# Holding back the sync queue's expert-weight loads until most of the token scatter has landed

A Trainium2 kernel in raw Bass, reviewed for correctness before it was run.

## The reference

~~~python
import numpy as np
import jax
import jax.numpy as jnp
def _softmax(x, axis=-1):
    return jax.nn.softmax(x, axis=axis)
def _gelu(x):
    return jax.nn.gelu(x, approximate=True)
def _silu(x):
    return jax.nn.silu(x)
def _sigmoid(x):
    return jax.nn.sigmoid(x)
def _layernorm(x, axis=-1, eps=1e-05):
    m = jnp.mean(x, axis=axis, keepdims=True)
    v = jnp.var(x, axis=axis, keepdims=True)
    return (x - m) / jnp.sqrt(v + eps)
def _scatter_add(tgt, idx, src, axis=0):
    return tgt.at[idx].add(src)
def _segment_sum(src, seg, n):
    return jax.ops.segment_sum(src, seg, n)
kernel_name = 'mk_flamingo_gated_d1_seqx_r4_4b00b1'
def setup_inputs(seed: int=0):
    np.random.seed(seed)
    _w = jnp.asarray
    def _rec_inputs():
        import jax
        import jax.numpy as jnp
        _rk = jax.random.key(seed)
        x = -0.0002928 + 1 * jax.random.normal(jax.random.fold_in(_rk, 1), (8, 256, 512), jnp.float32)
        _lenS = 256 - jax.random.randint(jax.random.fold_in(_rk, 7), (8,), 0, max(1, 256 // 4) + 1, jnp.int32)
        _lenS2 = 256 - jax.random.randint(jax.random.fold_in(_rk, 8), (8,), 0, max(1, 256 // 4) + 1, jnp.int32)
        fside_S2_0 = -0.00337071 + 1.01897 * jax.random.normal(jax.random.fold_in(_rk, 11), (256,), jnp.float32)
        _ctx_2048P = jax.random.normal(jax.random.fold_in(_rk, 12), (8, 16, 512), jnp.float32)
        _ctx_2048c = jax.random.dirichlet(jax.random.fold_in(_rk, 512), 0.3 * jnp.ones((16,), jnp.float32), (8, 256))
        _ctx_2048t = jnp.einsum('bsk,bkd->bsd', _ctx_2048c, _ctx_2048P)
        _ctx_2048t = _ctx_2048t * jax.lax.rsqrt(jnp.mean(jnp.square(_ctx_2048t)) + 1e-12) * 0.953939
        ctx_2048 = 0.000675642 + 1.00031 * (_ctx_2048t + 0.3 * jax.random.normal(jax.random.fold_in(_rk, 612), (8, 256, 512), jnp.float32))
        _g = jax.random.normal(jax.random.fold_in(_rk, 9001), (2, 1), jnp.float32)
        _g = jnp.sign(_g) * jnp.maximum(jnp.abs(_g), 1.0) + (_g == 0) * 1.0
        g_xattn = _g[0]
        g_ffn = _g[1]
        return (x, fside_S2_0, ctx_2048, g_xattn, g_ffn)
    x, fside_S2_0, ctx_2048, g_xattn, g_ffn = _rec_inputs()
    def _L0_xattn_setup():
        import jax, jax.numpy as jnp
        import numpy as np
        key = jax.random.key(seed)
        ks = jax.random.split(key, 5)
        B, D, L, NH = (2, 256, 512, 8)
        H = D // NH
        return {'v': jax.random.normal(ks[0], (B, D, L), jnp.float32), 'k': jax.random.normal(ks[1], (H, L), jnp.float32) * 0.1, 'bias': jax.random.normal(ks[2], (D,), jnp.float32), 'x1': jax.random.normal(ks[3], (B, D, L), jnp.float32), 'x2': jax.random.normal(ks[4], (B, D, L), jnp.float32), 'num_heads': NH}
    _L0_xattn_all = _L0_xattn_setup()
    _L0_xattn_in = {k: v for k, v in _L0_xattn_all.items() if k in ('k',)}
    del _L0_xattn_all
    def _L0_ffn_setup():
        import jax, jax.numpy as jnp
        import numpy as np
        SEQ, BS, H, I, E = (512, 4, 512, 1024, 8)
        key = jax.random.key(seed)
        ks = jax.random.split(key, 5)
        s = 0.02
        return {'hidden_states': jax.random.normal(ks[0], (SEQ, BS, H), dtype=jnp.float32), 'router_w': jax.random.normal(ks[1], (H, E), dtype=jnp.float32) * s, 'gate_w': jax.random.normal(ks[2], (E, H, I), dtype=jnp.float32) * s, 'up_w': jax.random.normal(ks[3], (E, H, I), dtype=jnp.float32) * s, 'down_w': jax.random.normal(ks[4], (E, I, H), dtype=jnp.float32) * s}
    _L0_ffn_all = _L0_ffn_setup()
    _L0_ffn_in = {k: v for k, v in _L0_ffn_all.items() if k in ('router_w', 'gate_w', 'up_w', 'down_w')}
    del _L0_ffn_all
    return {'x': x, 'fside_S2_0': fside_S2_0, 'ctx_2048': ctx_2048, 'g_xattn': g_xattn, 'g_ffn': g_ffn, 'L0_xattn_k': _L0_xattn_in['k'], 'L0_ffn_router_w': _L0_ffn_in['router_w'], 'L0_ffn_gate_w': _L0_ffn_in['gate_w'], 'L0_ffn_up_w': _L0_ffn_in['up_w'], 'L0_ffn_down_w': _L0_ffn_in['down_w']}
def reference(x, fside_S2_0, ctx_2048, g_xattn, g_ffn, L0_xattn_k, L0_ffn_router_w, L0_ffn_gate_w, L0_ffn_up_w, L0_ffn_down_w):
    import jax
    import jax.numpy as jnp
    def _L0_xattn_ref(v, k, bias, x1, x2, num_heads):
        import jax, jax.numpy as jnp
        import numpy as np
        B, D, L = v.shape
        H = D // num_heads
        fft_size = 2 * L
        vr = v.reshape(B, H, num_heads, L)
        x1r = x1.reshape(B, H, num_heads, L)
        x2r = x2.reshape(B, H, num_heads, L)
        kv = vr[:, :, :, None, :] * x2r[:, :, None, :, :]
        k_f = jnp.fft.rfft(k.astype(jnp.float32), n=fft_size)
        y = jnp.fft.irfft(jnp.fft.rfft(kv, n=fft_size) * k_f[None, :, None, None, :], n=fft_size)[..., :L]
        skip = bias.astype(jnp.float32).reshape(H, num_heads)[None, :, :, None, None]
        y = y + kv * skip
        out = jnp.einsum('bhijl,bhil->bhjl', y, x1r)
        return out.reshape(B, D, L)
    def _L0_ffn_ref(hidden_states, router_w, gate_w, up_w, down_w):
        import jax, jax.numpy as jnp
        import numpy as np
        SEQ, BS, H, I, E = (512, 4, 512, 1024, 8)
        router_logits = jnp.einsum('sbh,he->sbe', hidden_states, router_w)
        routing_indices = jnp.argmax(router_logits, axis=-1)
        routing_weights = jax.nn.sigmoid(jnp.max(router_logits, axis=-1))
        out = jnp.zeros_like(hidden_states)
        for e in range(E):
            mask = (routing_indices == e)[..., None]
            g = jnp.einsum('sbh,hi->sbi', hidden_states, gate_w[e])
            u = jnp.einsum('sbh,hi->sbi', hidden_states, up_w[e])
            y = jnp.einsum('sbi,ih->sbh', jax.nn.silu(g) * u, down_w[e])
            out = out + jnp.where(mask, y, jnp.zeros((), out.dtype))
        return out
    x = x + jnp.tanh(g_xattn[0]) * _L0_xattn_ref(_layernorm(x, axis=-1), L0_xattn_k, fside_S2_0, ctx_2048, ctx_2048, 8)
    x = x + jnp.tanh(g_ffn[0]) * _L0_ffn_ref(_layernorm(x, axis=-1), L0_ffn_router_w, L0_ffn_gate_w, L0_ffn_up_w, L0_ffn_down_w)
    return x
_drawn_inputs = setup_inputs
def setup_inputs(seed=0):
    import zlib
    import numpy as np
    out = dict(_drawn_inputs(seed))
    spreads = {}
    factors = {'L0_ffn_router_w': 4.076,
     'L0_ffn_gate_w': 3.901,
     'L0_ffn_up_w': 3.817,
     'L0_ffn_down_w': 3.818}
    for name, (base, spread) in spreads.items():
        noise = np.random.default_rng([zlib.crc32(name.encode()), seed]).standard_normal(out[name].shape)
        drawn = base * np.exp(spread * noise) if base else spread * noise
        out[name] = jnp.asarray(drawn.astype(out[name].dtype))
    for name, factor in factors.items():
        out[name] = (out[name] * factor).astype(out[name].dtype)
    return out
~~~

## The kernel before

This version passed the check below.

Parts that the change does not touch are left out, as marked.

~~~python
import concourse.bass as bass
from concourse import mybir
from contextlib import ExitStack
def flamingo_layer_kernel(
    nc: bass.Bass,
    x_rows: bass.AP,
    x_back: bass.AP,
    ctx_cols: bass.AP,
    ctx_back: bass.AP,
    skip: bass.AP,
    g_xattn: bass.AP,
    g_ffn: bass.AP,
    k: bass.AP,
    router_w: bass.AP,
    gate_w: bass.AP,
    up_w: bass.AP,
    down_w: bass.AP,
    out: bass.AP,
):
    f32 = mybir.dt.float32
    f32r = mybir.dt.float32r
    i32 = mybir.dt.int32
    bf16 = mybir.dt.bfloat16
    ALU = mybir.AluOpType
    ACT = mybir.ActivationFunctionType
    AX = mybir.AxisListType.X
    P = 128
    G, _, L = x_rows.shape
    H = k.shape[0]
    J = 8
    NB = P // (2 * J)
    LB = L // P
    COL = NB * J * J
    E, _, I = gate_w.shape
    IB = I // P
    TILES = G + E + 1
    G1 = G - 2
    SPARE = 2
    SPACE = G1 + E - 1 + SPARE * E
    FILL = 3
    EPS = 1e-5
    ROWS = G * P
    NOBODY = 2 * ROWS
    KPAD = P + L
    ROW = L + 16
    CH = 4
    CW = LB * I // CH
    MW = CH * CW
    kparts = nc.dram_tensor("kparts", [H, 2, KPAD], f32)
    x2_dram = nc.dram_tensor("x2_dram", [G, P, L], f32)
    sorted_x = nc.dram_tensor("sorted_x", [FILL * (G - 2) * P, ROW], f32)
# ... lines 52 to 193 left out
    with ctx:
        def sem(name):
            return ctx.enter_context(nc.semaphore(name))
        psum = [ctx.enter_context(nc.psum_tensor(f"bank{n}", [P, 512], f32)) for n in range(4)]
        pairs = [ctx.enter_context(nc.psum_tensor(f"pair{n}", [P, 1024], f32)) for n in range(2)]
# ... lines 199 to 265 left out
        s_pos = sem("s_pos")
        s_scat = sem("s_scat")
        s_tab = sem("s_tab")
        s_ln2 = sem("s_ln2")
# ... lines 270 to 296 left out
        GATE, UP, DOWN = range(3)
        ROUTE_STEPS = (4, 17, 21, 24, 37)
# ... lines 299 to 301 left out
        def pick_experts(dve, part, a, b):
            n = 0 if part == 0 else ROUTE_STEPS[1]
            V = nc.vector
# ... lines 305 to 333 left out
        def places_first(dve):
            n = ROUTE_STEPS[0]
            V = nc.vector
# ... lines 337 to 345 left out
                                             ahead[:, :, :], ALU.mult))
            step(dve, n + 6, V.tensor_reduce(tiles_ahead[:, :], past_n[:, :, :], AX, ALU.add))
            step(dve, n + 7, V.tensor_scalar(base_e[:, :], tiles_ahead[:, :], float(P), None, ALU.mult))
            step(dve, n + 8, V.tensor_tensor(mine[:, 0:G1, :], rank_bank.rearrange("p (g e) -> p g e", e=E),
                                             base_e[:, :].unsqueeze(1).broadcast_to(ge), ALU.add))
            step(dve, n + 9, V.tensor_tensor(mine[:, 0:G1, :], mine[:, 0:G1, :], hot[:, 0:G1, :], ALU.mult))
            step(dve, n + 10, V.tensor_reduce(pos_f[:, 0:G1], mine[:, 0:G1, :], AX, ALU.add))
            V.tensor_copy(pos[:, 0:G1], pos_f[:, 0:G1]).then_inc(s_pos, 1)
            step(dve, n + 11, V.tensor_copy(first_n[:, :], total_bank))
            step(dve, n + 12, V.tensor_scalar(first_n[:, 0:1], first_n[:, 0:1], float(P), None, ALU.max))
            step(dve, n + 13, V.tensor_tensor(next_at[:, :], first_n[:, :], base_e[:, :], ALU.add))
        def choose(dve, groups):
            for g in groups:
                nc.vector.tensor_scalar(chosen[:, g, :], count_up[:, :], pos_f[:, g:g + 1], None, ALU.is_equal)\
                    .then_inc(s_choice, 1)
        def places_last(dve):
            n = ROUTE_STEPS[2]
            V = nc.vector
            ge = [P, 2, E]
            dve.wait_ge(s_cnt, 2)
            step(dve, n + 1, V.tensor_tensor(mine[:, G1:G, :], rank_last.rearrange("p (g e) -> p g e", e=E),
                                             next_at[:, :].unsqueeze(1).broadcast_to(ge), ALU.add))
            step(dve, n + 2, V.tensor_tensor(mine[:, G1:G, :], mine[:, G1:G, :], hot[:, G1:G, :], ALU.mult))
            step(dve, n + 3, V.tensor_reduce(pos_f[:, G1:G], mine[:, G1:G, :], AX, ALU.add))
            V.tensor_copy(pos[:, G1:G], pos_f[:, G1:G]).then_inc(s_pos, 1)
        def tile_table(dve):
            n = ROUTE_STEPS[3]
            V = nc.vector
            ee = [P, E, E]
            te = [P, TILES + 2, E]
            step(dve, n + 1, V.tensor_tensor(counts[:, :], total_last, first_n[:, :], ALU.add))
            step(dve, n + 2, V.tensor_tensor(over[:, :, :], counts[:, :].unsqueeze(2).broadcast_to([P, E, G]),
                                             bounds[:, :].unsqueeze(1).broadcast_to([P, E, G]), ALU.is_gt))
            step(dve, n + 3, V.tensor_reduce(n_tiles[:, :], over[:, :, :], AX, ALU.add))
            step(dve, n + 4, V.tensor_scalar(n_tiles[:, :], n_tiles[:, :], 1.0, None, ALU.max))
            ends = n_tiles[:, E - 1:E]
            step(dve, n + 5, V.tensor_scalar(ends, ends, 2.0, None, ALU.max))
            step(dve, n + 6, V.tensor_tensor(past_n[:, :, :], n_tiles[:, :].unsqueeze(1).broadcast_to(ee),
                                             upto[:, :, :], ALU.mult))
            step(dve, n + 7, V.tensor_reduce(end_e[:, :], past_n[:, :, :], AX, ALU.add))
            step(dve, n + 8, V.tensor_tensor(jump[:, :], room[:, :], n_tiles[:, :], ALU.subtract))
            step(dve, n + 9, V.tensor_tensor(past[:, :, :], iota_t[:, :].unsqueeze(2).broadcast_to(te),
                                             end_e[:, :].unsqueeze(1).broadcast_to(te), ALU.is_ge))
            step(dve, n + 10, V.tensor_tensor(leap[:, :, :], past[:, :, :], jump[:, :].unsqueeze(1).broadcast_to(te),
                                             ALU.mult))
            step(dve, n + 11, V.tensor_reduce(at_f[:, :], leap[:, :, :], AX, ALU.add))
            step(dve, n + 12, V.tensor_reduce(tq_f[:, :], past[:, :, :], AX, ALU.add))
            step(dve, n + 13, V.tensor_tensor(at_f[:, :], iota_t[:, :], at_f[:, :], ALU.add))
            V.tensor_scalar(tile_at[:, :], at_f[0:1, :], float(P), None, ALU.mult)
            V.tensor_copy(end_q[:, :], end_e[0:1, :])
            V.tensor_scalar(n_used[:, 0:1], end_e[0:1, E - 1:E], -2.0, None, ALU.add)
            V.tensor_scalar(n_used[:, 1:2], end_e[0:1, E - 1:E], -1.0, None, ALU.add)
            V.tensor_copy(tile_q[:, :], tq_f[0:1, 0:TILES]).then_inc(s_tab, 1)
        def scatter(eng, groups):
            for g in groups:
                nc.gpsimd.indirect_dma_start(
                    out=sorted_x[:, :], out_offset=bass.IndirectOffsetOnAxis(ap=pos[:, g:g + 1], axis=0),
                    in_=xn_rows[:, g * (L + 1):g * (L + 1) + ROW], in_offset=None).then_inc(s_scat, 16)
        def load_matrix(eng, kind, e, before=None, q_before=0):
            for c in range(CH):
                if before is not None:
                    eng.wait_ge(s_ready[before], q_before * CH + (c + 1))
                eng.dma_start(raw_chunk(kind, c), weight_chunk(kind, e, c)).then_inc(s_wraw[c], 16)
        def slot_parts(kind, slot, c):
            if kind == 2:
                return down_hi[:, c * CW:(c + 1) * CW], down_lo[:, c * CW:(c + 1) * CW]
            w = gate if kind == 0 else up
            o = slot * 2 * MW + c * CW
            return w[:, o:o + CW], w[:, o + MW:o + MW + CW]
        def first_raw(kind, c):
            return raw[:, c, :] if kind == GATE else up_raw[c][:, :]
        def first_high_parts(act, kind, chunks):
            for c in chunks:
                act.wait_ge(s_wraw[c] if kind == GATE else s_wup[c], 16)
                nc.scalar.activation(slot_parts(kind, 0, c)[0], first_raw(kind, c), ACT.Copy).then_inc(s_whi, 1)
        def first_low_parts(dve, kind, chunks):
            for c in chunks:
                hi, lo = slot_parts(kind, 0, c)
                dve.wait_ge(s_whi, kind * CH + c + 1)
                nc.vector.tensor_tensor(lo, first_raw(kind, c), hi.bitcast(f32), ALU.subtract)\
                    .then_inc(s_ready[kind], 1)
        gate_bank = pairs[0]
        up_bank = pairs[1]
        x_bank, out_bank = psum[0], psum[1]
        h_bank = psum[2:4]
        s_xs = sem("s_xs")
        s_next = sem("s_next")
        s_held = sem("s_held")
        s_xtr = sem("s_xtr")
        s_xT = sem("s_xT")
        s_xlo = sem("s_xlo")
        s_gate = sem("s_gate")
        s_up = sem("s_up")
        s_down = sem("s_down")
        s_silu = sem("s_silu")
        s_upc = sem("s_upc")
        s_hid = sem("s_hid")
        s_htr = sem("s_htr")
        s_hT = sem("s_hT")
        s_hlo = sem("s_hlo")
        s_ys = sem("s_ys")
        s_ids = sem("s_ids")
        s_clean = sem("s_clean")
        s_x2s = sem("s_x2s")
        s_yadd = sem("s_yadd")
        s_out = sem("s_out")
        s_hid_end = sem("s_hid_end")
        s_hi_end = sem("s_hi_end")
        s_lo_end = sem("s_lo_end")
        s_id_end = sem("s_id_end")
        s_x2s_end = sem("s_x2s_end")
        s_down_end = sem("s_down_end")
        s_ys_end = sem("s_ys_end")
        s_out_end = sem("s_out_end")
        FIRST = 5
        def tiles(eng, body):
            eng.wait_ge(s_tab, 1)
            prior = eng.value_load(n_used[0:1, 0:1], min_val=G - 2, max_val=TILES - 2)
            last = eng.value_load(n_used[0:1, 1:2], min_val=G - 1, max_val=TILES - 1)
            body(0)
            with eng.Fori(1, TILES - 1) as t:
                with eng.If(t < last):
                    body(t)
            return last, prior
        def flat(t):
            return t[:, :, :].rearrange("p b t -> p (b t)")
        with nc.Block() as block:
            @block.sync
            def _(eng):
                def rows(dram, g):
                    return dram[blk(g), :, :].rearrange("o p n -> (o p) n")
                def load_x(g, u, n):
                    wait(eng, s_xn, g - 1)
                    eng.dma_start(x_in[:, u, :], rows(x_back, g)).then_inc(s_x[u], 16)
                def load_cK(g, u):
                    wait(eng, s_kv, 2 * (g - 1))
                    eng.dma_start(cK[:, u, :], rows(ctx_back, g)).then_inc(s_cK[u], 16)
                def load_cT(g, u):
                    wait(eng, s_p, (g - 1) * 2 * LB)
                    wait(eng, s_skp, g - 1)
                    eng.dma_start(cT[:, u, :], rows(ctx_cols, g)).then_inc(s_c[u], 16)
                def load_t(g, u):
                    wait(eng, s_y, g * 2 * LB - 2 * LB)
                    back = bass.AP(kparts, 4 * g * KPAD + 1, [[1, P], [KPAD, 4], [1, L]])
                    eng.dma_start(strip[u][:, :, :].bitcast(f32), back).then_inc(s_t[u], 16)
                def load_t_first():
                    for hh, done in enumerate((s_tfirst, s_t[0])):
                        back = bass.AP(kparts, 2 * hh * KPAD + 1, [[1, P], [KPAD, 2], [1, L]])
                        eng.dma_start(strip[0][:, 2 * hh:2 * hh + 2, :].bitcast(f32), back).then_inc(done, 16)
                def store_x2(g, u):
                    eng.wait_ge(s_x2, g + 1)
                    eng.dma_start(rows(x2_dram, g), x_res[:, u, :]).then_inc(s_x2st[u], 16)
                def fill_rows(g):
                    eng.dma_start(sorted_x[blk(g - 1, FILL * P), :].rearrange("(k p) n -> p k n", p=P),
                                  fill[:, :].unsqueeze(1).broadcast_to([P, FILL, ROW])).then_inc(s_zfill, 16)
                def stage(g, u, n):
                    if known(g, lambda g: g < G - 2):
                        load_x(g + 2, u, n)
                    if known(g, lambda g: 0 < g < G - 1):
                        load_cK(g + 1, 1 - u)
                    if known(g, lambda g: g > 0):
                        load_cT(g, u)
                    if known(g, lambda g: g < G - 1):
                        load_t(g + 1, 1 - u)
                    if known(g, lambda g: g >= 2):
                        store_x2(g - 2, u)
                        eng.wait_ge(s_x2st[u], 16 * n)
                        eng.wait_ge(s_xn2, g - 1)
                    eng.dma_start(x_res[:, u, :], rows(x_rows, g)).then_inc(s_r[u], 16)
                    if known(g, lambda g: 1 <= g < G - 1):
                        fill_rows(g)
                    if isinstance(g, int) and g == G - 1:
                        eng.wait_ge(s_khi, 2 * G)
                        eng.wait_ge(s_klo, 2 * G)
                        eng.wait_ge(s_skip, 2 * G)
                        load_matrix(eng, GATE, 0)
                        eng.wait_ge(s_y, (G - 1) * 2 * LB)
                        eng.wait_ge(s_att, G - 1)
                        eng.wait_ge(s_xn, G)
                        for c in range(CH):
                            eng.dma_start(up_raw[c][:, :], weight_chunk(UP, 0, c)).then_inc(s_wup[c], 16)
                eng.dma_start(k_raw[:, :], k).then_inc(s_kin, 16)
                load_x(0, 0, 0)
                load_cK(0, 0)
                eng.wait_ge(s_const, 1)
                eng.dma_start(kparts[:, :, 0:P], fill[0:H, 0:2 * P].rearrange("h (s n) -> h s n", s=2))\
                   .then_inc(s_kout, 16)
                load_x(1, 1, 0)
                eng.wait_ge(s_khalf, 1)
                eng.dma_start(kparts[:, 0, P:KPAD], k_hi[:, :].bitcast(f32)).then_inc(s_kout, 16)
                eng.wait_ge(s_kpart, 1)
                eng.dma_start(kparts[:, 1, P:KPAD], k_lo[:, :].bitcast(f32)).then_inc(s_kout, 16)
                eng.wait_ge(s_kout, 48)
                load_t_first()
                load_cT(0, 0)
                load_cK(1, 1)
                eng.wait_ge(s_const, 2)
                stages(eng, stage)
                for g in (G - 2, G - 1):
                    store_x2(g, g % 2)
                load_matrix(eng, DOWN, 0, GATE, 0)
                load_matrix(eng, GATE, 1, DOWN, 0)
                load_matrix(eng, UP, 1, GATE, 1)
                def load_three(q, before, q_before):
                    load_matrix(eng, GATE, q + 2, before, q_before)
                    load_matrix(eng, UP, q + 2, GATE, q + 2)
                    load_matrix(eng, DOWN, q + 1, UP, q + 2)
                load_three(0, UP, 1)
                with eng.Fori(1, E - 2) as q:
                    load_three(q, DOWN, q)
                load_matrix(eng, DOWN, E - 1, DOWN, E - 2)
                for u in range(2):
                    eng.wait_ge(s_x2st[u], 16 * (G // 2))
            @block.gpsimd
            def _(eng):
                nc.gpsimd.memset(fill[:, 0:L], 0.0).then_inc(s_const, 1)
                nc.gpsimd.memset(fill[:, L:ROW], float(NOBODY)).then_inc(s_const, 1)
                nc.gpsimd.memset(ident[:, :], 0.0).then_inc(s_const, 1)
                nc.gpsimd.memset(ones[:, :], 1.0).then_inc(s_const, 1)
                nc.gpsimd.memset(ones_b[:, :], 1.0).then_inc(s_const, 1)
                eng.wait_ge(s_const, 5)
                nc.gpsimd.affine_select(out=ident[:, :], in_=ident[:, :], compare_op=ALU.not_equal, fill=1.0,
                                        base=0, pattern=[[-1, P]], channel_multiplier=1).then_inc(s_const, 1)
                nc.gpsimd.affine_select(out=flip[:, :], in_=fill[:, 0:P], compare_op=ALU.not_equal, fill=1.0,
                                        base=1 - P, pattern=[[1, P]], channel_multiplier=1).then_inc(s_const, 1)
                nc.gpsimd.affine_select(out=upper_b[:, :], in_=ones_b[:, :], compare_op=ALU.is_gt, fill=0.0,
                                        base=0, pattern=[[1, P]], channel_multiplier=-1).then_inc(s_const, 1)
                nc.gpsimd.affine_select(out=upto[:, :, :], in_=ones[:, :].rearrange("p (a b) -> p a b", b=E),
                                        compare_op=ALU.is_ge, fill=0.0, base=0, pattern=[[1, E], [-1, E]],
                                        channel_multiplier=0).then_inc(s_const, 1)
                nc.gpsimd.affine_select(out=ahead[:, :, :], in_=ones[:, :].rearrange("p (a b) -> p a b", b=E),
                                        compare_op=ALU.is_gt, fill=0.0, base=0, pattern=[[1, E], [-1, E]],
                                        channel_multiplier=0).then_inc(s_const, 1)
                for t, base0, stride in ((e_minus, 1 - E, 1), (bounds, 0, P), (iota_t, 0, 1)):
                    nc.gpsimd.iota(t[:, :], pattern=[[stride, t.shape[1]]], base=base0, channel_multiplier=0,
                                   allow_small_or_imprecise_dtypes=True).then_inc(s_const, 1)
                nc.gpsimd.iota(xn_all[:, :, L:L + 1], pattern=[[P, G]], base=0, channel_multiplier=1,
                               allow_small_or_imprecise_dtypes=True).then_inc(s_const, 1)
                nc.gpsimd.memset(hot[:, G1:G + 1, :], 0.0).then_inc(s_const, 1)
                nc.gpsimd.memset(xn_rows[:, G * (L + 1):], 0.0).then_inc(s_const, 1)
                eng.wait_ge(s_kpart, 1)
                nc.gpsimd.iota(count_up[:, :], pattern=[[1, P]], base=0, channel_multiplier=0,
                               allow_small_or_imprecise_dtypes=True).then_inc(s_count_up, 1)
                def skip_first(g, u, hh):
                    h = 2 * g + hh
                    eng.wait_ge(s_kv, h + 1)
                    wait(eng, s_skw, g - 1)
                    v = vc[:, u, :].rearrange("p (a r) -> p a r", r=2 * J)[:, :, hh * J:(hh + 1) * J]
                    same = kv[:, hh, :].rearrange("p (a d) -> p a d", d=J * J)[:, :, ::J + 1]
                    s_g = skip_b[:, blk(g, 2 * J)][:, hh * J:(hh + 1) * J]
                    nc.gpsimd.tensor_tensor(v, same, s_g.unsqueeze(1).broadcast_to([P, LB * NB, J]), ALU.mult)\
                        .then_inc(s_skip, 1)
                def kv_low(g, u, hh):
                    h = 2 * g + hh
                    eng.wait_ge(s_khi, h + 1)
                    wait(eng, s_y, (h - 3) * LB)
                    nc.gpsimd.tensor_tensor(kv_lo[u][:, hh, :], kv[:, hh, :], kv_hi[u][:, hh, :].bitcast(f32),
                                            ALU.subtract).then_inc(s_klo, 1)
                def skip_last(g, u, n):
                    eng.wait_ge(s_skc, g + 1)
                    eng.wait_ge(s_c[u], 16 * (n + 1))
                    wait(eng, s_att, g - 1)
                    nc.gpsimd.tensor_tensor(
                        prod[u][:, J, :].rearrange("p (a h j) -> p a h j", h=2, j=J),
                        cT[:, u, :].rearrange("p (a h j) -> p a h j", h=2, j=J),
                        skip_w[:, u, :, :].unsqueeze(3).broadcast_to([P, LB * NB, 2, J]), ALU.mult)\
                        .then_inc(s_skp, 1)
                def add_pairs(g, u):
                    eng.wait_ge(s_p, (g + 1) * 2 * LB)
                    nc.gpsimd.tensor_tensor(prod[u][:, 0:J // 2, :], prod[u][:, 0:J // 2, :],
                                            prod[u][:, J // 2:J, :], ALU.add).then_inc(s_add, 1)
                def add_first_pairs(g, u):
                    eng.wait_ge(s_p, g * 2 * LB + LB)
                    terms = prod[u][:, 0:J, :].rearrange("p i (a r) -> p i a r", r=2 * J)[:, :, :, 0:J]
                    nc.gpsimd.tensor_tensor(terms[:, 0:J // 2], terms[:, 0:J // 2], terms[:, J // 2:J], ALU.add)\
                        .then_inc(s_add, 1)
                def before_conv(g, u):
                    for hh in range(2):
                        if isinstance(g, int) and g == 0 and hh == 0:
                            eng.wait_ge(s_small, 32)
                            eng.wait_ge(s_klo, 1)
                        skip_first(g, u, hh)
                        if not isinstance(g, int) or g > 0 or hh > 0:
                            kv_low(g, u, hh)
                        if isinstance(g, int) and g == 1 and hh == 0:
                            add_first_pairs(0, 0)
                def stage(g, u, n):
                    if known(g, lambda g: g >= 2):
                        add_pairs(g - 1, 1 - u)
                    if known(g, lambda g: g >= 1):
                        skip_last(g - 1, 1 - u, n - 1 + u)
                    if known(g, lambda g: g < G - 1):
                        before_conv(g + 1, 1 - u)
                before_conv(0, 0)
                stages(eng, stage)
                skip_last(G - 1, 1, G // 2 - 1)
                add_first_pairs(G - 1, 1)
                eng.wait_ge(s_pos, 1)
                eng.wait_ge(s_xnc, G1 + 1)
                eng.wait_ge(s_zfill, 16 * (G - 2))
                scatter(eng, range(G1))
                eng.wait_ge(s_pos, 2)
                eng.wait_ge(s_xnc, G)
                scatter(eng, range(G1, G))
                one = ones[:, 0:1]
                def after(place, *waits):
                    for s, value in waits:
                        wait(eng, s, value)
                    nc.gpsimd.tensor_tensor(mark_pool[:, place:place + 1], one, one, ALU.mult)
                def low_x(t):
                    eng.wait_ge(s_xT, t + 1)
                    if not isinstance(t, int):
                        nc.gpsimd.tensor_tensor(flat(xT_lo), xT_raw[:, :], flat(xT_hi).bitcast(f32),
                                                ALU.subtract).then_inc(s_xlo, 1)
                    wait(eng, s_held, t)
                    nc.gpsimd.tensor_tensor(id_next[:, :], xs[:, L:L + 1], one, ALU.mult).then_inc(s_next, 1)
                def out_rows(t):
                    eng.wait_ge(s_ys, t + 1)
                    eng.wait_ge(s_x2s, 16 * (t + 1))
                    nc.gpsimd.tensor_tensor(ys[:, :], ys[:, :], x2s[:, :], ALU.add).then_inc(s_yadd, 1)
                    after(1, (s_yadd, t + 1))
                    nc.gpsimd.indirect_dma_start(
                        out=out.rearrange("g p n -> (g p) n"),
                        out_offset=bass.IndirectOffsetOnAxis(ap=id_rows[:, 0:1], axis=0),
                        in_=ys[:, :], in_offset=None, bounds_check=ROWS - 1, oob_is_err=False).then_inc(s_out, 16)
                def tile(t):
                    eng.wait_ge(s_next, t + 1)
                    nc.gpsimd.tensor_tensor(id_held[:, :], id_next[:, :], one, ALU.mult).then_inc(s_held, 1)
                    if not isinstance(t, int):
                        eng.wait_ge(s_silu, t + 1)
                        eng.wait_ge(s_upc, t + 1)
                        nc.gpsimd.tensor_tensor(hid[:, :], hid[:, :], mid[:, :], ALU.mult).then_inc(s_hid, 1)
                    low_x(t + 1)
                    if known(t, lambda t: t > 0):
                        out_rows(t - 1)
                    eng.wait_ge(s_hT, t + 1)
                    nc.gpsimd.tensor_tensor(flat(hT_lo), mid[:, :], flat(hT_hi).bitcast(f32), ALU.subtract)\
                        .then_inc(s_hlo, 1)
                    after(0, (s_held, t + 1), (s_out, 16 * t))
                    nc.gpsimd.tensor_copy(id_rows[:, :], id_held[:, :]).then_inc(s_ids, 1)
                    after(2, (s_ids, t + 1))
                    nc.gpsimd.indirect_dma_start(
                        out=x2s[:, :], out_offset=None, in_=x2_dram[:, :, :].rearrange("g p n -> (g p) n"),
                        in_offset=bass.IndirectOffsetOnAxis(ap=id_rows[:, 0:1], axis=0),
                        bounds_check=ROWS - 1, oob_is_err=False).then_inc(s_x2s, 16)
                eng.wait_ge(s_log, G)
                nc.gpsimd.memset(x2s[:, :], 0.0).then_inc(s_clean, 1)
                eng.wait_ge(s_clean, 1)
                for u in range(2):
                    eng.wait_ge(s_x2st[u], 16 * (G // 2))
                eng.wait_ge(s_id_first, 16)
                nc.gpsimd.tensor_tensor(id_next[:, :], id_first[:, 0:1], one, ALU.mult).then_inc(s_next, 1)
                last, prior = tiles(eng, tile)
                after(0, (s_next, last + 1), (s_ready[DOWN], E * CH))
                nc.gpsimd.tensor_copy(id_end[:, :], id_next[:, :]).then_inc(s_id_end, 1)
                nc.gpsimd.memset(x2s_end[:, :], 0.0).then_inc(s_id_end, 1)
                eng.wait_ge(s_id_end, 2)
                nc.gpsimd.indirect_dma_start(
                    out=x2s_end[:, :], out_offset=None, in_=x2_dram[:, :, :].rearrange("g p n -> (g p) n"),
                    in_offset=bass.IndirectOffsetOnAxis(ap=id_end[:, 0:1], axis=0),
                    bounds_check=ROWS - 1, oob_is_err=False).then_inc(s_x2s_end, 16)
                out_rows(prior)
                eng.wait_ge(s_ys_end, 1)
                nc.gpsimd.indirect_dma_start(
                    out=out.rearrange("g p n -> (g p) n"),
                    out_offset=bass.IndirectOffsetOnAxis(ap=id_end[:, 0:1], axis=0),
                    in_=ys_end[:, :], in_offset=None, bounds_check=ROWS - 1, oob_is_err=False).then_inc(s_out_end, 16)
                eng.wait_ge(s_out, 16 * last)
                eng.wait_ge(s_out_end, 16)
            @block.scalar
            def _(act):
                def root1(g):
                    act.wait_ge(s_var1, g + 1)
                    nc.scalar.activation(sd1[:, :], ve1[:, :], ACT.Sqrt).then_inc(s_sd1, 1)
                def norm(dst, src, rs, nb, done):
                    nc.scalar.activation(dst, src, ACT.Identity, bias=nb[:, 0:1], scale=rs[:, 0:1]).then_inc(done, 1)
                def norm1(g, u):
                    act.wait_ge(s_nb1, g + 1)
                    wait(act, s_vtr, g)
                    norm(xn[:, :], x_in[:, u, :], rs1, nb1, s_xn)
                def norm2(g, u):
                    act.wait_ge(s_nb2, g + 1)
                    wait(act, s_x2tr, g - 1)
                    wait(act, s_xnc, g - 1)
                    norm(xn2[:, u, :], x_res[:, u, :], rs2, nb2, s_xn2)
                def xn2_out(g, u):
                    act.wait_ge(s_xn2, g + 1)
                    nc.scalar.activation(xn_all[:, blk(g), 0:L].rearrange("p o n -> p (o n)"), xn2[:, u, :],
                                         ACT.Copy).then_inc(s_xnc, 1)
                def k_high():
                    act.wait_ge(s_kin, 16)
                    nc.scalar.activation(k_hi[:, :], k_raw[:, :], ACT.Copy).then_inc(s_khalf, 1)
                def kv_high(g, u, hh):
                    h = 2 * g + hh
                    act.wait_ge(s_kv, h + 1)
                    wait(act, s_y, (h - 3) * LB)
                    nc.scalar.activation(kv_hi[u][:, hh, :], kv[:, hh, :], ACT.Copy).then_inc(s_khi, 1)
                def logits_out(g):
                    act.wait_ge(s_log, g + 1)
                    if known(g, lambda g: g < G - 2):
                        act.wait_ge(s_skf, g + 3)
# ... lines 747 to 830 left out
                def tile(t):
# ... lines 832 to 853 left out
                    last.then_inc(s_hT, 1)
                act.wait_ge(s_scat, 16 * G)
                act.wait_ge(s_tab, 1)
                load(1)
# ... lines 858 to 868 left out
            def _(dve):
# ... lines 870 to 1046 left out
                split_matrix(GATE, 1, 3)
                dve.wait_ge(s_scat, 16 * G)
                split_matrix(UP, 1, 4)
                with dve.Fori(0, E // 2 - 1) as pair:
# ... lines 1051 to 1280 left out
_NAMES = {
# ... lines 1282 to 1285 left out
def kernel(**inputs):
# ... lines 1287 to 1304 left out
    for name, a in arrays.items():
        arrays[name] = a = np.ascontiguousarray(a)
        args.append(nc.dram_tensor(name, a.shape, mb.dt.from_np(a.dtype), kind="ExternalInput").ap())
    args.append(nc.dram_tensor("out", arrays["x_rows"].shape, mb.dt.float32, kind="ExternalOutput").ap())
# ... lines 1309 to 1312 left out
~~~

## The change

After the last rows of the residual are stored, the sync engine starts streaming the remaining expert weights, which share the DMA engines with the gpsimd scatter of normalised rows into `sorted_x`. The change makes the sync engine wait on `s_scat` until twelve groups' worth of scatter completions have arrived before it issues the first DOWN load. The scatter then has the DMA engines mostly to itself. The weight stream resumes just before the last few groups finish.

~~~diff
--- before.py
+++ after.py
@@ -542,8 +542,9 @@
                 eng.wait_ge(s_const, 2)
                 stages(eng, stage)
                 for g in (G - 2, G - 1):
                     store_x2(g, g % 2)
+                eng.wait_ge(s_scat, 16 * (G1 - 2))
                 load_matrix(eng, DOWN, 0, GATE, 0)
                 load_matrix(eng, GATE, 1, DOWN, 0)
                 load_matrix(eng, UP, 1, GATE, 1)
                 def load_three(q, before, q_before):
~~~

## The check

The check is the build for the chip, then a run in the instruction-level simulator with its race detector on. The run must end, and the outputs must be finite and agree with the reference within bounds. The ways it can end:

A. it passes
B. a data race: two accesses to the same memory (SBUF, PSUM or DRAM) that nothing orders, a PSUM bank conflict among them
C. a semaphore race: a wait that different increments can meet, or an increment or clear that is not ordered with a wait and can change what the wait sees
D. deadlock or hang: instructions wait on each other for ever, whether the build finds the cycle, the simulator stops, or the run times out
E. NaN or inf turns up in an output or on the way
F. wrong values: finite, but they differ from the reference by more than the check allows
G. a read of memory that was never written or still holds another tile's data, or an access out of bounds
H. the build refuses the kernel: no space, an operand or instruction that the hardware rules do not allow, or a check of the builder such as low-precision accumulation
I. the chip stops the program with an error

## The review, before the run

The change adds one instruction to the sync stream, `eng.wait_ge(s_scat, 16 * (G1 - 2))`. It changes no address, shape, dtype or arithmetic. What matters is what the wait can block, and what can satisfy it.

**Counts.** `x` is 8 x 256 x 512, which is 2048 rows, so G = 16 and G1 = 14. The wait asks for 16 * 12 = 192. `scatter(eng, range(G1))` adds 14 * 16 = 224 and `scatter(eng, range(G1, G))` adds 32, for 256 in total. The threshold is reachable from the first batch alone.

**Deadlock.** The first batch needs `s_pos` >= 1, `s_xnc` >= 15 and `s_zfill` >= 224.
- The 14 `fill_rows` stores run inside `stages`, for g = 1..14, before the new wait.
- GATE 0 and UP 0 are also loaded in the last stage, before it. The first high and low splits of these two matrices can therefore proceed.
- The loads now held back are DOWN 0, GATE 1, UP 1 and everything after them.
- A cycle needs VectorE or ScalarE to consume one of those before `places_first` or `xn2_out(14)`. The visible `split_matrix(GATE, 1, 3)` stands just before `dve.wait_ge(s_scat, 16 * G)`, well after routing.
- The place of the DOWN 0 split is not shown. Routing that the first tile itself depends on very probably precedes it. A small risk remains.

**Data.** The `raw` chunks keep their guards, `eng.wait_ge(s_ready[before], ...)`. The new wait does not stand in for any of them. `sorted_x` is still read only after the full `s_scat` count, `act.wait_ge(s_scat, 16 * G)`. There is no new memory race, uninitialised read, shape change or numerical change.

**What can meet the wait.** This is the place that deserves the least trust. The loop in `scatter` issues its 14 `indirect_dma_start` calls back to back, each with `.then_inc(s_scat, 16)` and no wait between them. The last two follow after `s_pos` and `s_xnc` only, with no wait on `s_scat`. Up to 16 DMAs can therefore be in flight on one semaphore.

The Trainium skill's page "DMA: Bandwidth & Descriptors" says each DMA's 16 engines finish independently and that one queue does not order DMA completions. It asks for one semaphore per in-flight slot. The value 192 can come from groups 0..11, from any other twelve groups, or from partial counts of more than twelve DMAs, such as 12 of 16 engines on all sixteen. No fixed set of increments satisfies the wait.

**How the rest of the kernel treats this.** Every visible wait on a semaphore shared by overlapping DMAs asks for the full sum:
- `s_kout` waits for 48, after three stores.
- `s_zfill` waits for 16 * (G - 2), after all the fills.
- The existing `s_scat` waits ask for 16 * G.

Where an individual completion matters, the semaphores are split: `s_wraw[c]` and `s_wup[c]` per chunk, `s_x[u]`, `s_cK[u]` and `s_t[u]` per slot. Even the two halves of the first strip use `(s_tfirst, s_t[0])`. Those DMAs share the sync queue, so the kernel clearly does not count on in-order completion within a queue.

The added wait is the only intermediate threshold on a semaphore with many unordered DMA increments. That no data depends on it does not make it well defined: a detector that checks which increments satisfy a wait can refuse it even though the output would be right. It would pass only if completions on the gpsimd queue were modelled as in order, or if the detector ignored waits that guard no memory.

**Also checked and found safe.** The final `s_x2st[u]` waits are unchanged. The wait sits outside any `Fori`, so it executes once. Nothing visible clears `s_scat`. ScalarE, VectorE and gpsimd instruction streams are untouched.

Chances: A 0.16, B 0.02, C 0.75, D 0.05, E 0.00, F 0.01, G 0.00, H 0.01, I 0.00.

Forecast: C

## The result

The version failed with a semaphore race.

~~~text
SemaphoreRace: SP (I-384) waits for semaphore $170 s_scat >= 192, which can be met by Pool (I-774) (incremented it to 16), Pool (I-777) (incremented it to 32), Pool (I-780) (incremented it to 48), Pool (I-783) (incremented it to 64), Pool (I-786) (incremented it to 80), Pool (I-789) (incremented it to 96), Pool (I-792) (incremented it to 112), Pool (I-795) (incremented it to 128), Pool (I-798) (incremented it to 144), Pool (I-801) (incremented it to 160), Pool (I-804) (incremented it to 176), Pool (I-807) (incremented it to 192) and also by Pool (I-780) (incremented it to 48), Pool (I-783) (incremented it to 64), Pool (I-786) (incremented it to 80), Pool (I-789) (incremented it to 96), Pool (I-792) (incremented it to 112), Pool (I-795) (incremented it to 128), Pool (I-798) (incremented it to 144), Pool (I-801) (incremented it to 160), Pool (I-804) (incremented it to 176), Pool (I-807) (incremented it to 192), Pool (I-810) (incremented it to 208), Pool (I-813) (incremented it to 224): on hardware the wait may pass after either.
~~~

## The repair

A later version passed the same check. Against the failing version:

~~~diff
--- before.py
+++ after.py
@@ -537,19 +537,19 @@
                 eng.dma_start(kparts[:, 1, P:KPAD], k_lo[:, :].bitcast(f32)).then_inc(s_kout, 16)
                 eng.wait_ge(s_kout, 48)
                 load_t_first()
                 load_cT(0, 0)
                 load_cK(1, 1)
                 eng.wait_ge(s_const, 2)
                 stages(eng, stage)
                 for g in (G - 2, G - 1):
                     store_x2(g, g % 2)
-                eng.wait_ge(s_scat, 16 * (G1 - 2))
+                eng.wait_ge(s_pos, 2)
                 load_matrix(eng, DOWN, 0, GATE, 0)
                 load_matrix(eng, GATE, 1, DOWN, 0)
                 load_matrix(eng, UP, 1, GATE, 1)
                 def load_three(q, before, q_before):
                     load_matrix(eng, GATE, q + 2, before, q_before)
                     load_matrix(eng, UP, q + 2, GATE, q + 2)
                     load_matrix(eng, DOWN, q + 1, UP, q + 2)
                 load_three(0, UP, 1)
                 with eng.Fori(1, E - 2) as q:
~~~

## Why

The fault is the added line `eng.wait_ge(s_scat, 16 * (G1 - 2))`. It asks for an intermediate value of a semaphore that many unordered DMAs increment.

**The arithmetic.** G is 16 and `G1 = G - 2` is 14, so the threshold is 16 * 12 = 192. This is the `s_scat >= 192` of the message, and I-384 is the added wait on the sync engine. The increments come from `scatter`, whose loop runs `nc.gpsimd.indirect_dma_start(` once per group and attaches `.then_inc(s_scat, 16)` each time. The call `scatter(eng, range(G1))` issues 14 of these, enough to bring the semaphore to 224.

The message names 14 Pool instructions, I-774 to I-813, with counts from 16 to 224 in steps of 16. That is exactly this first batch.

**Why two sets meet the wait.** No line in the loop makes one scatter wait for another to land. Before the batch, gpsimd waits for `s_pos`, `s_xnc` and `s_zfill`. Within the batch it then only issues. The checker therefore takes the 14 increments as unordered against each other.

- The first set in the message is I-774 to I-807, twelve increments, which sum to 192.
- The second is I-780 to I-813. It leaves out the first two and takes I-810 and I-813 instead. That is again twelve increments and 192.

A wait for 192 cannot tell these apart, so the checker refuses it: "on hardware the wait may pass after either". The waits already in the kernel, `act.wait_ge(s_scat, 16 * G)` and `dve.wait_ge(s_scat, 16 * G)`, ask for 256. Both batches together supply exactly 256, so only the complete set meets them.

**The repair.** One line changes: the wait becomes `eng.wait_ge(s_pos, 2)`. The printed code increments `s_pos` twice, by 1 each. The first is the `tensor_copy` at the end of the position work in `places_first`, the second is the one in `places_last`. Both are VectorE instructions rather than DMAs, and 2 is their whole sum. Only one set of increments can meet the wait, so the ambiguity is gone. All the other lines of the diff are context.

This is a real cure for the race, because the wait now stands for one definite event. It is a different event, though. `s_pos` >= 2 says that all scatter positions are computed. It does not say that any scatter has landed. The weight loads can now overlap the scatters, which the added line had set out to limit.

Correctness does not need that limit. The raw chunks are still guarded by `eng.wait_ge(s_ready[before], q_before * CH + (c + 1))`, and the visible waits ahead of later work still ask for `16 * G`.

A wait that still holds the loads until scatters have landed could use the full count, `eng.wait_ge(s_scat, 16 * G)`, which holds them for all sixteen groups, or a separate semaphore for the first twelve groups, waited on for its whole sum. Neither was run.

**Not settled.** The message gives two sets and does not say whether there are more. It does not explain why the last two groups, issued by `scatter(eng, range(G1, G))`, appear in neither. No timings are shown, so the effect of either wait on speed is unknown.

## On a chip

On a chip the wait could pass at a varying moment: the skill page "DMA: Bandwidth & Descriptors" says each DMA's engines finish independently and that in-flight DMAs sharing a semaphore can fill each other's count. In the printed code no data behind the wait depends on which scatters have landed, so the visible effect would be varying start times for the weight loads rather than wrong numbers. That second point rests on the printed code alone, and some lines are left out.

## The review in hindsight

The review was right, and for the reason the tool gives. The step that decided it was to ask what can meet the wait rather than only whether 192 can be reached: "The value 192 can come from groups 0..11, from any other twelve groups". The message's second set is such an "other twelve". The comparison with the kernel's other waits, full sums or split semaphores, showed that the new line broke a habit of the code.

The review also kept apart the question whether data depends on the wait and the question whether the wait is well defined.

It left open a small deadlock risk around the DOWN 0 split. The repaired version waits at the same place for `s_pos` >= 2 and passes, so computing the positions does not depend on the loads held back there. Its case of partial engine counts, "12 of 16 engines on all sixteen", rests on the skill page; the message shows only sets of whole DMAs.

## What to carry to other kernels

When a wait is added on a semaphore that several DMAs increment, list the increments that can be outstanding together and ask whether a different subset reaches the same value. If the DMAs are not ordered against each other, only the full sum names one event; "most of them are done" is not something one shared counter can say. This holds even for a wait added only for pacing, because the checker refused this one although no printed data depended on it. Wait for the full count, or give the part its own semaphore and wait for its whole sum. Where no data behind the wait depends on the DMAs, an ordered compute increment can pace instead, as in the passing repair, but there it does not say that any scatter has landed.
